# A change to a kernel

A Trainium2 kernel in raw Bass. Each change is traced through the code before it is run; then its result is given, and at the end why.

## The inputs

From the reference program:

~~~python
kernel_name = 'mk_gnn_ffn_d1_gnn_r8_0ffe34'
~~~

The reference program's inputs, by name, type and shape:

~~~text
x: float32 [6250, 256]
src: int32 [100000]
dst: int32 [100000]
L0_gnn_W: float32 [256, 256]
L0_gnn_att_src: float32 [8, 32]
L0_gnn_att_dst: float32 [8, 32]
L0_gnn_bias: float32 [256]
L0_gnn_ln_scale: float32 [256]
L0_gnn_ln_bias: float32 [256]
L0_ffn_W_gat: float32 [256, 16]
L0_ffn_att_src: float32 [4, 4]
L0_ffn_att_dst: float32 [4, 4]
L0_ffn_b_gat: float32 [16]
L0_ffn_ln_gamma: float32 [16]
L0_ffn_ln_beta: float32 [16]
L0_ffn_W1: float32 [4, 256, 512]
L0_ffn_b1: float32 [4, 512]
L0_ffn_W2: float32 [4, 512, 256]
L0_ffn_b2: float32 [4, 256]
L0_ffn_edge_index: int32 [2, 131072]
~~~

## The kernel

This version passes the check below. Parts that the changes do not touch are left out, as marked.

~~~python
import concourse.bass as bass
from concourse import mybir
from contextlib import ExitStack
N = 6250
T = 49
NP = T * 128
D = 256
BLK = 128
CH = 4
NSL = 4
SPREAD = 60.0
class Queue:
    def __init__(self, name, sem):
        self.name, self.sem, self.count, self.items, self.seen = name, sem, 0, [], {}
    def wait(self, *tokens):
        for tok in tokens:
            if tok is None:
                continue
            sem, value = tok
            if self.seen.get(id(sem), 0) >= value:
                continue
            self.seen[id(sem)] = value
            self.items.append(lambda eng, sem=sem, value=value: eng.wait_ge(sem, value))
    def do(self, fn, *waits):
        self.wait(*waits)
        self.count += 1
        self.items.append(lambda eng, fn=fn: fn(eng).then_inc(self.sem, 1))
        return (self.sem, self.count)
    def raw(self, fn, *waits):
        self.wait(*waits)
        self.items.append(lambda eng, fn=fn: fn(eng))
    def dma(self, fn, line, *waits):
        self.wait(*waits)
        line.count += 16
        self.items.append(lambda eng, fn=fn, sem=line.sem: fn(eng).then_inc(sem, 16))
        return (line.sem, line.count)
    def emit(self, eng):
        for item in self.items:
            item(eng)
class Line:
    def __init__(self, sem):
        self.sem, self.count = sem, 0
    def now(self):
        return (self.sem, self.count)
def build(nc, x_d, src_d, dst_d, W_d, as_d, ad_d, bias_d, lns_d, lnb_d, Wg_d, gas_d, gad_d, bg_d, gam_d, bet_d,
          W1_d, b1_d, W2_d, b2_d, ei_d, out_d, force=("unsorted",)):
    f32, i32, u32, i16, f16 = (mybir.dt.float32, mybir.dt.int32, mybir.dt.uint32, mybir.dt.int16, mybir.dt.float16)
    ALU = mybir.AluOpType
    ACT = mybir.ActivationFunctionType
    X = mybir.AxisListType.X
    ctx = ExitStack()
    with ctx:
        def sb(name, shape, dt=f32):
            return ctx.enter_context(nc.sbuf_tensor(name, shape, dt))
        def pb(name, shape, dt=f32):
            return ctx.enter_context(nc.psum_tensor(name, shape, dt))
        def sem(name):
            return ctx.enter_context(nc.semaphore(name))
        lines = []
        def line(name):
            lines.append(Line(sem(name)))
            return lines[-1]
        def queues(tag):
            return tuple(Queue(n, sem(f"q_{n}{tag}")) for n in ("dve", "act", "pe", "pool", "sp"))
        V, A, P, G, S = main = queues("")
        v, a, g, pe = nc.vector, nc.scalar, nc.gpsimd, nc.tensor
        ENG = {"dve": v, "act": a, "pe": pe, "pool": g, "sp": nc.sync}
        flags = sb("flags", [1, 16], i32)
        def when(index, ready, subs, ends):
            starts = [(q.sem, q.count) for q in main if q.count] + [ln.now() for ln in lines if ln.count and ln not in ends]
            finals = [(q.sem, q.count) for q in subs if q.count] + [ln.now() for ln in ends if ln.count]
            for mq, sq in zip(main, subs):
                taken, sq.items = sq.items, []
                def item(eng, taken=taken, name=sq.name):
                    reg = eng.alloc_register(f"flag{index}_{name}")
                    eng.wait_ge(*ready)
                    eng.load([reg], flags[0:1, index:index + 1])
                    with eng.If_ne(reg, 0):
                        for st in starts:
                            eng.wait_ge(*st)
                        for it in taken:
                            it(eng)
                        for fi in finals:
                            eng.wait_ge(*fi)
                    eng.free_register(reg)
                mq.items.append(item)
        class Graph:
            pass
        g1, g2 = Graph(), Graph()
        g1.n, g1.E, g1.J, g1.H, g1.C = 1, 100000, 782, 8, 32
        g2.n, g2.E, g2.J, g2.H, g2.C = 2, 131072, 1024, 4, 4
        for q in (g1, g2):
            q.F = q.H * q.C
            q.R = q.F + q.H
            q.NCH = -(-(-(-q.E // BLK) + T) // CH) * CH
            q.K = -(-q.NCH // BLK)
            q.table = nc.dram_tensor(f"table{q.n}", (NP, q.R), f32).ap()
            q.asrc = nc.dram_tensor(f"asrc{q.n}", (NP, q.H), f32).ap()
            q.tm_d = nc.dram_tensor(f"tm{q.n}", (2 * q.K * 128,), i16).ap()
            q.dl = sb(f"dl{q.n}", [128, q.NCH])
            q.tab = sb(f"tab{q.n}", [128, (T + 1) * 2 * q.H])
            q.tm = sb(f"tmr{q.n}", [1, 2 * q.K * 128], i16)
            q.cum = sb(f"cum{q.n}", [128, T])
            q.flagrow = sb(f"fr{q.n}", [1, 8])
        idx1f = sb("idx1", [128, 1664])
        g1.idx = idx1f[:, 0:g1.NCH].bitcast(u32)
        g2.idx = sb("idx2", [128, g2.NCH], u32)
        slots1 = nc.dram_tensor("slots1", (g1.NCH * BLK, 2), i32).ap()
        slots2 = nc.dram_tensor("slots2", (g2.NCH * BLK, 1), i32).ap()
        rowS_d = nc.dram_tensor("rowS", (g1.J, BLK), i32).ap()
        rowD_d = nc.dram_tensor("rowD", (g1.J, BLK), i32).ap()
        Y_d = nc.dram_tensor("Y", (NP, 4, D), f32).ap()
        big = sb("big", [128, (T + 1) * g1.R])
        x_f = sb("x_sb", [128, T * D])
        x_sb = x_f[:, :].rearrange("p (t d) -> p t d", d=D)
        acc1 = big[:, :].rearrange("p (t r) -> p t r", r=g1.R)
        acc2f = sb("acc2", [128, (T + 1) * g2.R])
        acc2 = acc2f[:, :].rearrange("p (t r) -> p t r", r=g2.R)
        xT = acc1
        early = sb("early", [128, 4608])
        def part(lo, n, dt=f32):
            ap = early[:, lo:lo + n]
            return ap if dt == f32 else ap.bitcast(dt)
        Wt = part(0, 512).rearrange("p (k d) -> p k d", k=2)
        attB = part(512, 512).rearrange("p (k d) -> p k d", k=2)
        fold = part(1024, 512).rearrange("p (k d) -> p k d", k=2)
        xn = part(1536, 512).rearrange("p (k d) -> p k d", k=2)
        xTb = part(2048, 512).rearrange("p (s k n) -> p s k n", s=2, k=2)
        hrow = part(2560, 528).rearrange("p (s r) -> p s r", s=2)
        Wx1 = part(3088, 544).rearrange("p (k d) -> p k d", k=2)
        biasB, lnsB, lnbB = part(3632, 256), part(3888, 256), part(4144, 256)
        Wx2 = sb("Wx2", [128, 2, 24])
        gatB = sb("gatB", [128, 2, 16])
        gB = sb("gB", [128, 3, 16])
        b2B = sb("b2B", [128, 4, D])
        b1c = sb("b1c", [128, 4, 4])
        iota = sb("iota", [128, 128])
        ident = sb("ident", [128, 128])
        tri = sb("tri", [128, 128])
        ones = sb("ones", [128, 128])
        pidx = sb("pidx", [128, 9])
        rmask = sb("rmask", [128, 1])
        epsc = sb("epsc", [128, 1])
        iota16 = sb("iota16", [128, g2.NCH], f16)
        cnt, tot, pre, nch, dd, off, junk = (sb(n, [128, T]) for n in ("cnt", "tot", "pre", "nch", "dd", "off", "junk"))
        nchi = sb("nchi", [128, T], i32)
        tcn = sb("tcn", [128, 9])
        t128 = sb("t128", [128, 9])
        tci = sb("tci", [128, 2, 9], i16)
        pair = sb("pair", [128, 9])
        pairu = sb("pairu", [128, 9], u32)
        small = sb("small", [128, 32])
        small4 = sb("small4", [128, 4 * T])
        PRE2 = 24
        pbank = [pb(f"pb{i}", [128, 512]) for i in range(8)]
        free = [None] * 8
        l_x, l_w, l_e1, l_e2 = (line(n) for n in ("l_x", "l_w", "l_e1", "l_e2"))
        def tmp(i, dt, n=1024):
            ap = big[:, i * 1024:i * 1024 + n]
            return ap.bitcast(dt) if dt != f32 else ap
        def xtmp(i, dt, n=1024):
            ap = x_f[:, i * 1024:i * 1024 + n]
            return ap.bitcast(dt) if dt != f32 else ap
# ... lines 164 to 168 left out
        for buf, ap, o in ((src1, src_d, 0), (dst1, dst_d, 0), (nxt1, dst_d, 1)):
# ... lines 170 to 172 left out
            S.dma(lambda e, buf=buf, ap=ap, o=o, n=n: e.dma_start(
                buf[127:128, 0:n], ap[o + 127 * J1:g1.E].rearrange("(p j) -> p j", p=1)), l_e1)
        edges1 = l_e1.now()
        t = V.do(lambda e: v.memset(x_sb[:, T - 1, :], 0.0))
        xv = x_d[0:48 * 128, :].rearrange("(t p) d -> p t d", p=128)
# ... lines 178 to 180 left out
        def load(dst, srcap, *waits):
            return S.dma(lambda e: e.dma_start(dst, srcap, allow_slow_non_contiguous=True), l_w, *waits)
# ... lines 183 to 194 left out
        load(gB[:, 2, :], bet_d.partition_broadcast(128))
        load(b2B[:, :, :].rearrange("p e d -> p (e d)"), b2_d.rearrange("e d -> (e d)").partition_broadcast(128))
        weights_in = load(b1c[:, :, :], b1_d.rearrange("e (f p) -> p e f", p=128))
        imp = dict(allow_small_or_imprecise_dtypes=True)
        t = G.do(lambda e: g.iota(iota[:, :], [[1, 128]], base=0, channel_multiplier=0, **imp))
# ... lines 200 to 209 left out
        def tiles_of(Vq, dstI, bI, bF, sc, ready, step=None):
            t = Vq.do(lambda e: v.tensor_scalar(bI, dstI, 7, None, ALU.logical_shift_right), ready)
            t = Vq.do(lambda e: v.tensor_copy(bF, bI), t)
            for b in range(T):
                t = Vq.do(lambda e, b=b: v.tensor_scalar(sc, bF, float(b), 0.0, ALU.is_equal, ALU.add,
                                                         accum_out=cnt[:, b:b + 1]), t)
                yield t
        def totals(Vq, Pq, ready, banks):
            t = Pq.do(lambda e: pe.matmul(pbank[banks[0]][:, 0:T], ones[:, :], cnt[:, :], start=True, stop=True), ready, consts,
                      free[banks[0]])
            t = Pq.do(lambda e: pe.matmul(pbank[banks[1]][:, 0:T], tri[:, :], cnt[:, :], start=True, stop=True), free[banks[1]])
            t = Vq.do(lambda e: v.tensor_copy(tot[:, :], pbank[banks[0]][:, 0:T]), t)
            return Vq.do(lambda e: v.tensor_copy(pre[:, :], pbank[banks[1]][:, 0:T]), t)
        def prefix(Vq, cum, n, ready):
            return Vq.do(lambda e: v.tensor_tensor_scan(cum, ones[:, 0:T], n, 0.0, ALU.mult, ALU.add), ready, consts)
        def shift7(Vq, out, in_, add, ready):
            t = Vq.do(lambda e: v.tensor_scalar(nchi[:, :], in_, float(add), None, ALU.add), ready)
            t = Vq.do(lambda e: v.tensor_scalar(nchi[:, :], nchi[:, :], 7, None, ALU.arith_shift_right), t)
            return Vq.do(lambda e: v.tensor_copy(out, nchi[:, :]), t)
        def padded_chunks(Vq, cum, ready):
            t = shift7(Vq, nch[:, :], tot[:, :], 127, ready)
            return prefix(Vq, cum, nch[:, :], t)
        def offsets(Vq, cum, ready):
            t = Vq.do(lambda e: v.tensor_tensor(off[:, :], cum, nch[:, :], ALU.subtract), ready)
            t = Vq.do(lambda e: v.tensor_scalar(off[:, :], off[:, :], 128.0, -1.0, ALU.mult, ALU.add), t)
            return Vq.do(lambda e: v.tensor_tensor(off[:, :], off[:, :], pre[:, :], ALU.add), t)
        def tile_map(q, Vq, Sq, tag, ready):
# ... lines 237 to 241 left out
            K = q.K
            Vq.do(lambda e: v.tensor_scalar(tci[:, 0, 0:K], tcn[:, 0:K], float(q.R), None, ALU.mult), t)
            t = Vq.do(lambda e: v.tensor_scalar(tci[:, 1, 0:K], tcn[:, 0:K], float(2 * q.H), None, ALU.mult))
            for w in range(2):
                for k in range(K):
                    Sq.dma(lambda e, w=w, k=k: e.dma_start(
                        q.tm_d[(w * K + k) * 128:(w * K + k + 1) * 128].rearrange("(p o) -> p o", o=1), tci[:, w, k:k + 1]), lt, t)
            Sq.dma(lambda e: e.dma_start(q.tm[:, :], q.tm_d.rearrange("(a n) -> a n", a=1)), ll, lt.now())
            return t, ll.now(), [lt, ll]
        def ranks(Vq, q, bF, mask, sc, pos, ready):
            J = q.J
            onesJ = ones[:, 0:1].broadcast_to([128, J])
            t = Vq.do(lambda e: v.memset(pos, float(2 ** 26)), ready)
            for b in range(T):
                t = Vq.do(lambda e, b=b: v.tensor_scalar(mask, bF, float(b), None, ALU.is_equal), t)
                yield t
                t = Vq.do(lambda e, b=b: v.tensor_tensor_scan(sc, onesJ, mask, off[:, b:b + 1], ALU.mult, ALU.add), t)
                yield t
                t = Vq.do(lambda e, b=b: v.copy_predicated(pos, mask, sc), t)
                yield t
        def run(gen):
            t = None
            for t in gen:
                pass
            return t
# ... lines 267 to 269 left out
        S.dma(lambda e: e.dma_start(rowD_d.rearrange("a b -> (a b)").rearrange("(p j) -> p j", p=128), dst1), l_row)
        rows_out = l_row.now()
        t = run(tiles_of(V, dst1, bI1, bF1, sc1, edges1))
        t = V.do(lambda e: v.scalar_tensor_tensor(sc1, dst1, 1.0, nxt1, ALU.mult, ALU.is_gt, accum_out=small[:, 0:1]), t)
# ... lines 274 to 296 left out
        for k in range(g1.K):
            for rb, rd in ((R1S, rowS_d), (R1D, rowD_d)):
                G.dma(lambda e, k=k, rb=rb, rd=rd: e.indirect_dma_start(
                    out=rb[:, k, :], out_offset=None, in_=rd,
                    in_offset=bass.IndirectOffsetOnAxis(ap=pairu[:, k:k + 1], axis=0)), l_blk, rows_out, t)
        blocks_in = l_blk.now()
        t = P.do(lambda e: pe.matmul(pbank[0][:, 64:65], ones[:, :], small[:, 0:1], start=True, stop=True), t)
        flag1 = V.do(lambda e: v.tensor_copy(flags[0:1, 0:1], pbank[0][0:1, 64:65]), t)
        if "unsorted" in force:
            flag1 = V.do(lambda e: v.memset(flags[0:1, 0:1], 1), flag1)
        free[0] = free[1] = flag1
        U = VU, AU, PU, GU, SU = queues("u")
# ... lines 309 to 318 left out
        payu = tmp(8, i32, 2 * 832).rearrange("p (n w) -> p n w", w=2)
        t = VU.do(lambda e: v.tensor_copy(payu[:, 0:J1, 0], src1), l_fu.now(), t)
        t = VU.do(lambda e: v.tensor_copy(payu[:, 0:J1, 1], dst1), t)
        for j in range(J1):
            GU.dma(lambda e, j=j: e.indirect_dma_start(
                out=slots1, out_offset=bass.IndirectOffsetOnAxis(ap=bI1.bitcast(u32)[:, j:j + 1], axis=0),
                in_=payu[:, j, :], in_offset=None, bounds_check=BLK * g1.NCH - 1, oob_is_err=False), l_su, t, l_fu.now())
        t, _, endu = tile_map(g1, VU, SU, "u", t)
        rawu = tmp(8, i32, 7 * 256).rearrange("p (k n w) -> p k n w", k=7, w=2)
        full = g1.NCH // 128
        SU.dma(lambda e: e.dma_start(rawu[:, 0:full, :, :].rearrange("p k n w -> p k (n w)"),
                                     slots1[0:full * 128 * 128, :].rearrange("(k p n) w -> p k (n w)", p=128, n=128)), l_ru,
               l_su.now())
        SU.dma(lambda e: e.dma_start(rawu[0:g1.NCH - full * 128, full, :, :].rearrange("p n w -> p (n w)"),
                                     slots1[full * 128 * 128:g1.NCH * 128, :].rearrange("(p n) w -> p (n w)", n=128)), l_ru,
               l_su.now())
        t = VU.do(lambda e: v.tensor_copy(R1S, rawu[:, :, :, 0]), l_ru.now(), t)
        VU.do(lambda e: v.tensor_copy(R1D, rawu[:, :, :, 1]), t)
        t = None
# ... lines 338 to 348 left out
        bst = sb("bst", [128, T, 6])
        mv1 = sb("mv1", [128, T, 2])
        rs1 = sb("rs1", [128, T])
        mv2 = sb("mv2", [128, T, 2])
        rs2 = sb("rs2", [128, T])
        nb1 = sb("nb1", [128, T])
        nb2 = sb("nb2", [128, T])
        asall = sb("asall", [128, T, 8])
        l_h = [line(f"l_h{i}") for i in range(2)]
        def stat(get, mv, i, ready):
            t = V.do(lambda e: v.bn_stats(bst[:, i, :], get), ready)
            return V.do(lambda e: v.bn_aggr(mv[:, i, :], bst[:, i, :]), t)
        def rstd(mv, rs, nb, lo, hi, ready):
            r = A.do(lambda e: a.activation(rs[:, lo:hi], mv[:, lo:hi, 1], ACT.Sqrt, bias=epsc[:, :]), ready, consts)
            t = V.do(lambda e: v.reciprocal(rs[:, lo:hi], rs[:, lo:hi]), r)
            if nb is None:
                return t
            return V.do(lambda e: v.scalar_tensor_tensor(nb[:, lo:hi], mv[:, lo:hi, 0], -1.0, rs[:, lo:hi], ALU.mult, ALU.mult), t)
        fst = {"tT": {}, "tw": {}, "cp": {}, "hc": {}, "mm": {}}
        def features(q, Wx, keep_T, i, rs, nb, ready, n0):
            M = q.F + 2 * q.H
            s = i % 2
            tT, tw, cp, hcp, mm = (fst[k] for k in ("tT", "tw", "cp", "hc", "mm"))
            n = n0 + i
            va = A.do(lambda e: a.activation(xn[:, s, :], x_sb[:, i, :], ACT.Identity, scale=rs[:, i:i + 1], bias=nb[:, i:i + 1]),
                      ready, tT.get(n - 2))
            for k in range(2):
                tT[n] = P.do(lambda e, k=k: pe.transpose(pbank[s][:, k * 128:k * 128 + 128], xn[:, s, k * 128:k * 128 + 128],
                                                         ident[:, :]), va, cp.get(n - 2, free[s]))
            dst = xT[:, i, 0:256].rearrange("p (k n) -> p k n", k=2) if keep_T else xTb[:, s, :, :]
            cp[n] = V.do(lambda e: v.tensor_copy(dst, pbank[s][:, 0:256].rearrange("p (k n) -> p k n", k=2)), tT[n], mm.get(n - 2))
            for k in range(2):
                mm[n] = P.do(lambda e, k=k: pe.matmul(pbank[2 + s][:, 0:M], dst[:, k, :], Wx[:, k, :], start=k == 0,
                                                      stop=k == 1), cp[n], folded, tw.get(n - 2, free[2 + s]))
            hc = A.do(lambda e: a.copy(hrow[:, s, 0:q.R], pbank[2 + s][:, 0:q.R]), mm[n], hcp.get(n - 2))
            if keep_T:
                V.do(lambda e: v.tensor_copy(acc2[:, i, :], pbank[2 + s][:, 0:q.R]), hc)
            else:
                V.do(lambda e: v.tensor_copy(asall[:, i, 0:q.H], pbank[2 + s][:, q.F:q.R]), hc)
            tw[n] = V.do(lambda e: v.tensor_copy(q.tab[:, 2 * q.H * i:2 * q.H * i + q.H], pbank[2 + s][:, q.R:q.R + q.H]))
            hcp[n] = S.dma(lambda e: e.dma_start(q.table[128 * i:128 * i + 128, :], hrow[:, s, 0:q.R]), l_h[s], hc)
            q.table_in = [hcp[n], hcp.get(n - 1)]
            return tw[n]
        def peaks(q, last, index):
            H = q.H
            b = 4
            t = V.do(lambda e: v.tensor_reduce(small[:, 0:H], asall[:, :, 0:H].rearrange("p t h -> p h t"), X, ALU.max), last)
            t = V.do(lambda e: v.tensor_reduce(small[:, H:2 * H], asall[:, :, 0:H].rearrange("p t h -> p h t"), X, ALU.min), t)
            t = V.do(lambda e: v.tensor_scalar(small[:, H:2 * H], small[:, H:2 * H], -1.0, None, ALU.mult), t)
            t = P.do(lambda e: pe.transpose(pbank[b][0:2 * H, 0:128], small[:, 0:2 * H], ident[:, :]), t, free[b])
            t = V.do(lambda e: v.tensor_reduce(small[0:2 * H, 16:17], pbank[b][0:2 * H, 0:128], X, ALU.max), t)
            t = V.do(lambda e: v.tensor_scalar(small[0:2 * H, 0:2 * H], ident[0:2 * H, 0:2 * H], small[0:2 * H, 16:17], None,
                                               ALU.mult), t)
            t = P.do(lambda e: pe.matmul(pbank[b][:, 128:128 + 2 * H], ones[0:2 * H, :], small[0:2 * H, 0:2 * H], start=True,
                                         stop=True), t)
            peak = t = V.do(lambda e: v.tensor_copy(q.peak[:, :], pbank[b][:, 128:128 + 2 * H]), t)
            t = V.do(lambda e: v.tensor_tensor(q.flagrow[:, 0:H], q.peak[0:1, 0:H], q.peak[0:1, H:2 * H], ALU.add), t)
            t = V.do(lambda e: v.tensor_reduce(small[0:1, 20:21], q.flagrow[:, 0:H], X, ALU.max), t)
            t = V.do(lambda e: v.tensor_scalar(flags[0:1, index:index + 1], small[0:1, 20:21], SPREAD, None, ALU.is_gt), t)
            if "spread" in force:
                t = V.do(lambda e: v.memset(flags[0:1, index:index + 1], 1), t)
            free[b] = t
            return peak, t
        def shift_table(q, ready, own):
            H = q.H
            tabv = q.tab[:, 0:T * 2 * H].rearrange("p (t w) -> p t w", t=T)
            peak, flag = peaks(q, ready, q.n)
            t = V.do(lambda e: v.tensor_copy(tabv[:, :, H:2 * H], q.peak[:, 0:H].unsqueeze(1).broadcast_to([128, T, H])), flag)
            t = V.do(lambda e: v.memset(q.tab[:, T * 2 * H:(T + 1) * 2 * H], 0.0), t)
            q.pending = (flag, own)
            return t
        def finish_shift(q):
            H = q.H
            tabv = q.tab[:, 0:T * 2 * H].rearrange("p (t w) -> p t w", t=T)
            t = V.do(lambda e: v.tensor_tensor(tabv[:, :, H:2 * H], tabv[:, :, H:2 * H], tabv[:, :, 0:H], ALU.add),
                     (V.sem, V.count))
            return V.do(lambda e: v.scalar_tensor_tensor(tabv[:, :, H:2 * H], tabv[:, :, H:2 * H], 0.2,
                                                         tabv[:, :, H:2 * H], ALU.mult, ALU.max), t)
        xs = {n: sem("x_" + n) for n in ("v", "p", "z", "m", "go_p", "end_p")}
        def true_peaks(q, ready):
            H, R = q.H, q.R
            flag, own = q.pending
            xd, xr = Sb[:, 0, 1, 0:1], Sb[:, 0, 1, 8:8 + H]
            rows = (big if q.n == 1 else early)[:, 0:q.NCH * H].rearrange("p (c h) -> p c h", h=H)
            Z = Sb[:, 1, 0, :]
            ZH = Gb[:, 1, :, :].rearrange("p c r -> p (c r)")[:, 0:H * 128].rearrange("p (h n) -> p h n", n=128)
            red = small[:, 0:H]
            tabv = q.tab[:, 0:T * 2 * H].rearrange("p (t w) -> p t w", t=T)
            W = queues(f"w{q.n}")
            l_ta, l_tg = line(f"l_ta{q.n}"), line(f"l_tg{q.n}")
            W[4].dma(lambda e: e.dma_start(q.asrc.rearrange("(t p) h -> p t h", p=128), asall[:, :, 0:H]), l_ta)
            for c in range(q.NCH):
                W[3].dma(lambda e, c=c: e.indirect_dma_start(
                    out=rows[:, c, :], out_offset=None, in_=q.asrc,
                    in_offset=bass.IndirectOffsetOnAxis(ap=q.idx[:, c:c + 1], axis=0)), l_tg, l_ta.now())
            when(q.n, ready, W, [l_ta, l_tg])
            def enter(eng):
                reg = eng.alloc_register(f"xf{q.n}")
                eng.load([reg], flags[0:1, q.n:q.n + 1])
                return reg
            def on_v(eng):
                reg = enter(eng)
                rt = eng.alloc_register(f"xt{q.n}")
                with eng.If_ne(reg, 0):
                    if own:
                        v.tensor_copy(tabv[:, :, H:2 * H], asall[:, :, 0:H]).then_inc(xs["m"], 1)
                    else:
                        v.memset(q.tab[:, :].rearrange("p (t w) -> p t w", w=2 * H)[:, :, H:2 * H], -1e30).then_inc(xs["m"], 1)
                    eng.wait_ge(xs["m"], 1)
                    eng.sem_clear(xs["m"])
                    with eng.Fori(0, q.NCH) as i:
                        iv = eng.snap(i, min_val=0, max_val=q.NCH - 1)
                        v.tensor_copy(xr, rows[:, bass.ds(iv, 1), :].rearrange("p c h -> p (c h)")).then_inc(xs["v"], 1)
                        v.tensor_copy(xd, q.dl[:, bass.ds(iv, 1)]).then_inc(xs["v"], 1)
                        eng.wait_ge(xs["v"], 2)
                        v.tensor_scalar(Z, iota[:, :], xd, None, ALU.is_equal).then_inc(xs["v"], 1)
                        eng.wait_ge(xs["v"], 3)
                        v.tensor_scalar(Z, Z, -1.0, 1e30, ALU.add, ALU.mult).then_inc(xs["v"], 1)
                        eng.wait_ge(xs["v"], 4)
                        v.tensor_tensor(ZH, Z.unsqueeze(1).broadcast_to([128, H, 128]),
                                        xr.unsqueeze(2).broadcast_to([128, H, 128]), ALU.add).then_inc(xs["v"], 1)
                        eng.wait_ge(xs["p"], H)
                        for w in range(H // 4):
                            v.tensor_reduce(red[:, 4 * w:4 * w + 4], pbank[w][:, :].rearrange("p (h n) -> p h n", n=128), X,
                                            ALU.max).then_inc(xs["z"], 1)
                        eng.wait_ge(xs["z"], H // 4)
                        eng.load([rt], q.tm[0:1, bass.ds(iv + q.K * 128, 1)])
                        o = q.tab[:, bass.ds(eng.snap(rt, min_val=0, max_val=T * 2 * H) + H, H)]
                        v.tensor_tensor(o, o, red, ALU.max).then_inc(xs["m"], 1)
                        eng.wait_ge(xs["m"], 1)
                        eng.wait_ge(xs["end_p"], 1)
                        for n in ("v", "p", "z", "m", "end_p"):
                            eng.sem_clear(xs[n])
                        eng.sem_inc(xs["go_p"], 1)
                eng.free_register(rt)
                eng.free_register(reg)
            def on_p(eng):
                reg = enter(eng)
                with eng.If_ne(reg, 0):
                    with eng.Fori(0, q.NCH) as i:
                        eng.wait_ge(xs["v"], 5)
                        for h in range(H):
                            pe.transpose(pbank[h // 4][:, 128 * (h % 4):128 * (h % 4) + 128], ZH[:, h, :],
                                         ident[:, :]).then_inc(xs["p"], 1)
                        eng.wait_ge(xs["p"], H)
                        eng.sem_inc(xs["end_p"], 1)
                        eng.wait_ge(xs["go_p"], 1)
                        eng.sem_clear(xs["go_p"])
                eng.free_register(reg)
            V.items.append(on_v)
            P.items.append(on_p)
        for q in (g1, g2):
            q.peak = sb(f"peak{q.n}", [128, 2 * q.H])
        Gb = sb("Gb", [128, NSL, CH, g1.R])
        Sb = sb("Sb", [128, NSL, CH, 128])
        STb = sb("STb", [128, 2, CH, 128])
        zb = sb("zb", [128, NSL, CH, 8])
        zc = sb("zc", [128, NSL, CH, 8])
        t = x_in
        for i in range(T):
            t = stat(x_sb[:, i, :], mv1, i, x_in)
        st1 = rstd(mv1, rs1, nb1, 0, T, t)
        for i in range(T):
            last = features(g1, Wx1, False, i, rs1, nb1, st1, 0)
        when(0, flag1, U, [l_fu, l_su, l_ru] + endu)
        tab1 = shift_table(g1, last, False)
        K1 = g1.K
        t = V.do(lambda e: v.tensor_scalar(t128[:, 0:K1], tcn[:, 0:K1], -128.0, None, ALU.mult), blocks_in)
        dF, sF, ok = tmp(3, f32, 896), tmp(4, f32, 896), tmp(5, f32, 896)
        dF3, sF3, ok3 = (z.rearrange("p (k n) -> p k n", n=128) for z in (dF, sF, ok))
        for k in range(K1):
# ... lines 520 to 537 left out
        zero1 = V.do(lambda e: v.memset(big[:, :], 0.0), ready1)
        g1.tab_in = tab1
        def edge_pass(q, accf, Gt, lg, start, idx_in, dl_in, banks, fill, lo, hi, Q, tag):
            V, A, P, G, S = Q
            H, C, R, F = q.H, q.C, q.R, q.F
# ... lines 543 to 547 left out
            def alloc(e, nm):
                regs[nm] = [e.alloc_register(f"{nm}{tag}_{k}") for k in range(8 if nm == "dvr" else 4)]
            def rel(e, nm):
                for r in regs[nm]:
                    e.free_register(r)
            P.raw(lambda e: alloc(e, "per"))
            V.raw(lambda e: alloc(e, "dvr"))
            def g_gather(i):
                s = i % NSL
                for k in range(CH):
                    c = i * CH + k
                    gat[i] = G.dma(lambda e, k=k, s=s, c=c: e.indirect_dma_start(
                        out=Gt[s][:, k, :], out_offset=None, in_=q.table,
                        in_offset=bass.IndirectOffsetOnAxis(ap=q.idx[:, c:c + 1], axis=0)),
                        lg[s], agg.get(i - NSL), idx_in, *q.table_in)
            def v_onehot(i):
                s = i % NSL
                sd[i] = V.do(lambda e: v.tensor_tensor(Sb[:, s, :, :], iota[:, :].unsqueeze(1).broadcast_to([128, CH, 128]),
                                                       q.dl[:, i * CH:i * CH + CH].unsqueeze(2).broadcast_to([128, CH, 128]),
                                                       ALU.is_equal), agg.get(i - NSL), dl_in)
            def p_transpose(i):
                s = i % NSL
                for k in range(CH):
                    trp[i] = P.do(lambda e, k=k: pe.transpose(pbank[bT][:, k * 128:k * 128 + 128], Sb[:, s, k, :], ident[:, :]),
                                  sd[i], stc.get(i - 1, free[bT]))
            def a_stcopy(i):
                s = i % 2
                stc[i] = A.do(lambda e: a.copy(STb[:, s, :, :].rearrange("p c n -> p (c n)"), pbank[bT][:, :]), trp[i],
                              adg.get(i - 2))
            def p_adst(i):
                s = i % 2
                P.raw(lambda e: e.load(regs["per"], q.tm[0:1, q.K * 128 + i * CH:q.K * 128 + i * CH + CH]), *q.tm_in)
                for k in range(CH):
                    adg[i] = P.do(lambda e, k=k: pe.matmul(
                        pbank[bD][:, k * 16:k * 16 + 2 * H], STb[:, s, k, :],
                        q.tab[:, bass.ds(e.snap(regs["per"][k], min_val=0, max_val=T * 2 * H), 2 * H)], start=True, stop=True),
                        stc[i], q.tab_in, z3.get(i - 1, free[bD]))
            def v_score(i):
                s = i % NSL
                pv = pbank[bD][:, 0:64].rearrange("p (c w) -> p c w", w=16)
                t = V.do(lambda e: v.tensor_tensor(ar[s], Gt[s][:, :, F:R], pv[:, :, 0:H], ALU.add), adg[i], gat[i])
                t = V.do(lambda e: v.scalar_tensor_tensor(ar[s], ar[s], 0.2, ar[s], ALU.mult, ALU.max), t)
                z3[i] = V.do(lambda e: v.tensor_tensor(zt[s], ar[s], pv[:, :, H:2 * H], ALU.subtract), t, wex.get(i - NSL))
            def a_exp(i):
                s = i % NSL
                wex[i] = A.do(lambda e: a.activation(Gt[s][:, :, F:R], zt[s], ACT.Exp), z3[i])
            def v_message(c):
                i, k = divmod(c, CH)
                s = i % NSL
                hv = Gt[s][:, k, 0:F].rearrange("p (h c) -> p h c", c=C)
                msg[c] = V.do(lambda e: v.tensor_tensor(hv, hv, Gt[s][:, k, F:R].unsqueeze(2).broadcast_to([128, H, C]),
                                                        ALU.mult), wex[i])
            def p_sum(c):
                i, k = divmod(c, CH)
                s, b = i % NSL, bA[c % len(bA)]
                agg[i] = sm[c] = P.do(lambda e: pe.matmul(pbank[b][:, 0:R], Sb[:, s, k, :], Gt[s][:, k, :], start=True, stop=True),
                                      msg[c], add.get(c - len(bA), free[b]))
            def v_add(c):
                i, k = divmod(c, CH)
                b, rg = bA[c % len(bA)], 4 * (i % 2)
                if k == 0:
                    V.raw(lambda e: e.load(regs["dvr"][rg:rg + 4], q.tm[0:1, c:c + CH]), *q.tm_in)
                def f(e):
                    o = accf[:, bass.ds(e.snap(regs["dvr"][rg + k], min_val=0, max_val=T * R), R)]
                    return v.tensor_tensor(o, o, pbank[b][:, 0:R], ALU.add)
                add[c] = V.do(f, sm[c], add.get(c - 1, start))
            LAG = len(bA) - 1
# ... lines 615 to 644 left out
        XP = 512
        JP = J2 - XP
# ... lines 647 to 651 left out
        NB = 3
        hiF, loF, laneF, winF = bF2, sc2, pos2, xtmp(0, f32)
        addr2 = g2.dl[:, 0:1024].bitcast(i32)
        l_f2, l_s2, l_r2 = line("l_f2"), line("l_s2"), line("l_r2")
        S.dma(lambda e: e.dma_start(src2, ei_d[0, :].rearrange("(p j) -> p j", j=J2)), l_e2, x_free)
        S.dma(lambda e: e.dma_start(dst2, ei_d[1, :].rearrange("(p j) -> p j", j=J2)), l_e2)
        edges2 = l_e2.now()
        st = {}
        def sort2():
# ... lines 661 to 702 left out
            for j in range(JP):
# ... lines 704 to 710 left out
                for w in range(2):
                    for b, c0, c1 in segs:
                        used[j] = P.do(lambda e, w=w, b=b, c0=c0, c1=c1, n=n, j=j: pe.matmul(
                            pbank[b][:, 0:c1 - c0], Av[n][:, w, :], Bv[n][:, c0:c1], start=(j == 0 and w == 0),
                            stop=(j == JP - 1 and w == 1)), ta, free[b] if j == 0 else None)
                yield
            for b in (5, 6, 7):
                free[b] = used[JP - 1]
            st["sorted"] = used[JP - 1]
        SECT = list(range(204, g2.NCH // CH, 8)) + [g2.NCH // CH]
        scat = {"j": JP}
        def scatter2(n):
            for _ in range(n):
                j = scat["j"]
                if j >= J2:
                    return
                scat["j"] += 1
                G.dma(lambda e, j=j: e.indirect_dma_start(
                    out=slots2, out_offset=bass.IndirectOffsetOnAxis(ap=addr2.bitcast(u32)[:, j:j + 1], axis=0),
                    in_=src2[:, j:j + 1], in_offset=None, bounds_check=BLK * NC2 - 1, oob_is_err=False),
                    l_s2, st["addr"], l_f2.now())
        filler = sort2()
        state = {"done": False}
        NG1 = g1.NCH // CH
        def fill1(i):
            if not state["done"]:
                try:
                    next(filler)
                except StopIteration:
                    state["done"] = True
            if "addr" in st:
                st["n"] = st.get("n", 0) + 1
                if st["n"] > 24 and st["n"] % 4 == 0:
                    scatter2(1)
        lg1 = [line(f"l_g{i}") for i in range(NSL)]
        Gt1 = [Gb[:, s, :, :] for s in range(NSL)]
        done1 = edge_pass(g1, big, Gt1, lg1, zero1, ready1, ready1, (0, 1, (2, 3, 4)), fill1, 0, NG1, main, "a")
        for _ in filler:
            pass
        scatter2(J2)
        xin2 = {}
        t = V.do(lambda e: v.memset(x_sb[:, T - 1, :], 0.0), st["sorted"])
        l_x2s = [line(f"l_x2_{k}") for k in range(5)]
        for k in range(4):
            xin2[k] = S.dma(lambda e, k=k: e.dma_start(x_sb[:, 12 * k:12 * k + 12, :], xv[:, 12 * k:12 * k + 12, :]), l_x2s[k],
                            st["sorted"], st["loF"], l_f2.now())
        xin2[4] = S.dma(lambda e: e.dma_start(x_sb[0:N - 48 * 128, 48, :], x_d[48 * 128:N, :]), l_x2s[4], t)
        rec = sb("rec", [128, T, 8])
        t = V.do(lambda e: v.tensor_scalar(rec[:, :, :], acc1[:, 0:T, 256:264], 1e-16, None, ALU.add), done1)
        rect = V.do(lambda e: v.reciprocal(rec[:, :, :], rec[:, :, :]), t)
        ue, us, sta = {}, {}, {}
        def fin_a(i):
            s = i % 2
            u = acc1[:, i, 0:256]
            uh = u.rearrange("p (h c) -> p h c", c=32)
            xa = A.do(lambda e: a.activation(xn[:, s, :], x_sb[:, i, :], ACT.Identity, scale=rs1[:, i:i + 1], bias=nb1[:, i:i + 1]),
                      xin2[i // 12], ue.get(i - 2))
            t1 = V.do(lambda e: v.tensor_tensor(uh, uh, rec[:, i, :].unsqueeze(2).broadcast_to([128, 8, 32]), ALU.mult), rect)
            t1 = V.do(lambda e: v.tensor_tensor(u, u, biasB, ALU.add), t1)
            t1 = V.do(lambda e: v.tensor_tensor(u, u, xn[:, s, :], ALU.add), t1, xa)
            ue[i] = A.do(lambda e: a.activation(fold[:, s, :], u, ACT.Exp), t1, us.get(i - 2))
        def fin_b(i):
            s = i % 2
            u = acc1[:, i, 0:256]
            t0 = V.do(lambda e: v.tensor_scalar(fold[:, s, :], fold[:, s, :], 1.0, -1.0, ALU.min, ALU.add), ue[i])
            us[i] = V.do(lambda e: v.scalar_tensor_tensor(u, u, 0.0, fold[:, s, :], ALU.max, ALU.add), t0)
            sta[i] = stat(u, mv2, i, us[i])
        for i in range(T + 1):
            if i < T:
                fin_a(i)
            if i:
                fin_b(i - 1)
        lnr = rstd(mv2, rs2, None, 0, T, sta[T - 1])
        mv3 = mv1
        rs3, nb3 = rs1, nb1
        BT = 13
        r3 = {}
        for i in range(T + BT):
            if i < T:
                u = acc1[:, i, 0:256]
                t = V.do(lambda e, i=i, u=u: v.tensor_scalar(u, u, mv2[:, i, 0:1], rs2[:, i:i + 1], ALU.subtract, ALU.mult), lnr)
                t = V.do(lambda e, u=u: v.tensor_tensor(u, u, lnsB, ALU.mult), t)
                t = V.do(lambda e, u=u: v.tensor_tensor(u, u, lnbB, ALU.add), t)
                t = V.do(lambda e, i=i, u=u: v.tensor_tensor(x_sb[:, i, :], x_sb[:, i, :], u, ALU.add), t)
                if i == T - 1:
                    t = V.do(lambda e: v.tensor_scalar(x_sb[:, T - 1, :], x_sb[:, T - 1, :], rmask[:, :], None, ALU.mult), t)
                t = stat(x_sb[:, i, :], mv3, i, t)
                if i % BT == BT - 1 or i == T - 1:
                    lo = i // BT * BT
                    r3[i // BT] = rstd(mv3, rs3, nb3, lo, i + 1, t)
            if i >= BT:
                last2 = features(g2, Wx2, True, i - BT, rs3, nb3, r3[(i - BT) // BT], 100)
        featdone = [last2, (P.sem, P.count), (A.sem, A.count), l_h[0].now(), l_h[1].now()]
        xTdone = (V.sem, V.count)
        rawS = idx1f[:, 0:NC2].bitcast(i32)
        rawP = Gb[:, :, :, :].rearrange("p s c r -> p (s c r)")[:, 0:NC2].bitcast(i32)
        raw2_in = S.dma(lambda e: e.dma_start(rawS, slots2.rearrange("(p c) o -> p (c o)", p=128)), l_r2, l_s2.now(), l_f2.now(),
                        done1)
        for b, c0, c1 in ((5, 0, 512), (6, 512, 1024), (7, 1024, NC2)):
            t = V.do(lambda e, b=b, c0=c0, c1=c1: v.tensor_scalar(rawP[:, c0:c1], pbank[b][:, 0:c1 - c0], 1024.0, None, ALU.mult),
                     st["sorted"], done1)
            free[b] = t
        t = V.do(lambda e: v.tensor_tensor(rawP, rawP, rawS, ALU.add), t, raw2_in)
        t2 = V.do(lambda e: v.tensor_scalar(rawS, rawP, 8191, None, ALU.bitwise_and), t)
        t = V.do(lambda e: v.tensor_scalar(rawP, rawP, 13, None, ALU.logical_shift_right), t)
        t2 = V.do(lambda e: v.tensor_scalar(g2.idx[:, :], rawS, -1.0, float(N), ALU.mult, ALU.add), t2)
        ready2 = V.do(lambda e: v.tensor_scalar(g2.dl[:, :], rawP, -1.0, 128.0, ALU.mult, ALU.add), t)
        t = V.do(lambda e: v.tensor_copy(asall[:, :, 0:4], acc2[:, 0:T, 16:20]), last2)
        shift_table(g2, t, True)
        true_peaks(g2, g2.pending[0])
        g2.tab_in = finish_shift(g2)
        tab2 = g2.tab[:, 0:T * 8].rearrange("p (t w) -> p t w", t=T)
        zo = small4[:, :].rearrange("p (t h) -> p t h", h=4)
        t = V.do(lambda e: v.tensor_tensor(zo, acc2[:, 0:T, 16:20], tab2[:, :, 0:4], ALU.add), g2.tab_in)
        t = V.do(lambda e: v.scalar_tensor_tensor(zo, zo, 0.2, zo, ALU.mult, ALU.max), t)
        t = V.do(lambda e: v.tensor_tensor(zo, zo, tab2[:, :, 4:8], ALU.subtract), t)
        t = A.do(lambda e: a.activation(acc2[:, 0:T, 16:20], zo, ACT.Exp), t)
        for h in range(4):
            tt = V.do(lambda e, h=h: v.tensor_tensor(acc2[:, 0:T, 4 * h:4 * h + 4], acc2[:, 0:T, 4 * h:4 * h + 4],
                                                     acc2[:, 0:T, 16 + h:17 + h].broadcast_to([128, T, 4]), ALU.mult), t)
        start2 = V.do(lambda e: v.memset(acc2[:, T, :], 0.0), tt)
        W1s = early[:, 0:2048].rearrange("p (w k f) -> p w k f", w=2, k=2)
        W2s = early[:, 2048:4096].rearrange("p (w f d) -> p w f d", w=2, f=4)
        Gt2 = [early[:, 4096 + 80 * s:4096 + 80 * s + 80].rearrange("p (c r) -> p c r", r=20) for s in range(NSL)]
        hh = Gb[:, :, :, :].rearrange("p s c r -> p (s c r)")[:, 0:4096].rearrange("p (s f n) -> p s f n", s=2, f=4)
        Yb = idx1f[:, 0:1536].rearrange("p (s t d) -> p s t d", s=3, t=2)
        l_w1 = [line(f"l_w1{i}") for i in range(2)]
        l_y = [line(f"l_y{i}") for i in range(3)]
        groups = [(4 * i, 4) for i in range(12)] + [(48, 1)]
        blk = [(ei, gi) for ei in range(4) for gi in range(13)]
        use1, use2, wl, gel, mm2 = {}, {}, {}, {}, {}
        ffn = {"n1": 0, "n2": 0, "ny": 0}
        def wload(ei):
            s = ei % 2
            S.dma(lambda e: e.dma_start(W1s[:, s, :, :], W1_d[ei].rearrange("(k p) f -> p k f", p=128)), l_w1[s],
                  use1.get(ei - 2), g2.tab_in, *featdone)
            wl[ei] = S.dma(lambda e: e.dma_start(W2s[:, s, :, :], W2_d[ei].rearrange("(f p) d -> p f d", p=128)), l_w1[s],
                           use2.get(ei - 2))
        def up(bi):
            ei, gi = blk[bi]
            t0, nt = groups[gi]
            s, w = bi % 2, ei % 2
            for f in range(4):
                b = 5 + ffn["n1"] % 2
                ffn["n1"] += 1
                for k in range(2):
                    p = P.do(lambda e, k=k, f=f, b=b: pe.matmul(
                        pbank[b][:, 0:nt * 128], W1s[:, w, k, f * 128:f * 128 + 128],
                        xT[:, t0:t0 + nt, k * 128:k * 128 + 128], start=k == 0, stop=k == 1), wl[ei], free[b], xTdone)
                    if nt == 4 and k == 0:
                        yield
                gel[(bi, f)] = free[b] = A.do(lambda e, f=f, b=b: a.activation(hh[:, s, f, 0:nt * 128], pbank[b][:, 0:nt * 128],
                                                                               ACT.Gelu, bias=b1c[:, ei, f:f + 1]),
                                              p, mm2.get(bi - 2), start2)
                use1[ei] = p
                yield
        yslot = {}
        def down(bi):
            ei, gi = blk[bi]
            t0, nt = groups[gi]
            s, w = bi % 2, ei % 2
            for j in range(nt):
                ti = t0 + j
                b = (4, 7)[ffn["n2"] % 2]
                ffn["n2"] += 1
                for f in range(4):
                    p = P.do(lambda e, f=f, b=b, j=j: pe.matmul(pbank[b][:, 0:D], hh[:, s, f, j * 128:j * 128 + 128],
                                                                W2s[:, w, f, :], start=f == 0, stop=f == 3),
                             gel[(bi, f)], free[b])
                mm2[bi] = use2[ei] = p
                sl = ffn["ny"] % 3
                free[b] = V.do(lambda e, b=b, sl=sl, j=j: v.tensor_tensor(Yb[:, sl, j % 2, :], pbank[b][:, 0:D], b2B[:, ei, :],
                                                                          ALU.add), p, yslot.get(sl))
                if j % 2 or nt == 1:
                    n = 1 if nt == 1 else 2
                    yslot[sl] = S.dma(lambda e, sl=sl, ti=ti, n=n: e.dma_start(
                        Y_d[(ti - n + 1) * 128:(ti + 1) * 128, ei, :].rearrange("(t p) d -> p t d", p=128), Yb[:, sl, 0:n, :]),
                        l_y[sl], free[b])
                    ffn["ny"] += 1
                yield
        def experts():
            wload(0)
            wload(1)
            yield from up(0)
            for bi in range(len(blk)):
                gens = [up(bi + 1)] if bi + 1 < len(blk) else []
                gens.append(down(bi))
                while gens:
                    for gn in list(gens):
                        try:
                            next(gn)
                            yield
                        except StopIteration:
                            gens.remove(gn)
                if blk[bi][1] == 12 and blk[bi][0] + 2 < 4:
                    wload(blk[bi][0] + 2)
        fgen = experts()
        fst2 = {"n": 0, "done": False}
        def fill2(i):
            fst2["n"] += 1
            if not fst2["done"]:
                try:
                    next(fgen)
                except StopIteration:
                    fst2["done"] = True
        for _ in range(PRE2):
            fill2(0)
        lg2 = [line(f"l_gg{i}") for i in range(NSL)]
        done2 = edge_pass(g2, acc2f, Gt2, lg2, start2, ready2, ready2, (0, 1, (2, 3)), fill2, 0, SECT[0], main, "b")
        for _ in fgen:
            pass
        Z = queues("z")
        lgz = [line(f"l_gz{i}") for i in range(NSL)]
        for n in range(len(SECT) - 1):
# ... lines 925 to 927 left out
            when(4 + n, st["tails"], Z, lgz)
        done2 = (V.sem, V.count)
        late = STb[:, :, :, :].rearrange("p s c n -> p (s c n)")
        late2 = Sb[:, :, :, :].rearrange("p s c n -> p (s c n)")
        hk = late[:, 0:784].rearrange("p (t c) -> p t c", t=T)
# ... lines 933 to 936 left out
        m1, ct = late2[:, 1372:1421], late2[:, 1421:1470]
        t = V.do(lambda e: v.tensor_scalar(r1, acc2[:, 0:T, 16:20], 1e-16, None, ALU.add), done2, (P.sem, P.count))
        t = V.do(lambda e: v.reciprocal(r1, r1), t)
        for h in range(4):
            tt = V.do(lambda e, h=h: v.tensor_tensor(hk[:, :, 4 * h:4 * h + 4], acc2[:, 0:T, 4 * h:4 * h + 4],
                                                     r1[:, :, h:h + 1].broadcast_to([128, T, 4]), ALU.mult), t)
        def bc16(ap):
            return ap.unsqueeze(1).broadcast_to([128, T, 16])
        def col(ap, n):
            return ap.unsqueeze(2).broadcast_to([128, T, n])
# ... lines 947 to 978 left out
        NY = 6
        Yr = big[:, 0:NY * 2048].rearrange("p (s t e d) -> p s t e d", s=NY, t=2, e=4)
        l_yr = [line(f"l_yr{i}") for i in range(NY)]
        l_o = line("l_o")
        ffn_end = (P.sem, P.count)
        ydone = [z.now() for z in l_y]
        con = {}
        def yload(n):
            s = n % NY
            k = 1 if n == 24 else 2
            con[("in", n)] = S.dma(lambda e: e.dma_start(Yr[:, s, 0:k, :, :].rearrange("p t e d -> p t (e d)"),
                                                         Y_d[256 * n:256 * n + 128 * k, :, :].rearrange("(t p) e d -> p t (e d)", p=128)),
                                   l_yr[s], con.get(("out", n - NY)), ffn_end, *ydone)
        for n in range(NY):
            yload(n)
        for n in range(25):
# ... lines 995 to 1003 left out
            if n < 24:
                S.dma(lambda e, n=n: e.dma_start(out_d[n * 256:n * 256 + 256, :].rearrange("(t p) d -> p t d", p=128),
                                                 x_sb[:, 2 * n:2 * n + 2, :]), l_o, t)
            else:
                S.dma(lambda e: e.dma_start(out_d[48 * 128:N, :], x_sb[0:N - 48 * 128, 48, :]), l_o, t)
            if n + NY < 25:
                yload(n + NY)
        S.wait(l_o.now())
        block = ctx.enter_context(nc.Block())
        @block.sync
        def _(e):
            S.emit(e)
        @block.scalar
        def _(e):
            A.emit(e)
        @block.vector
        def _(e):
            V.emit(e)
        @block.tensor
        def _(e):
            P.emit(e)
        @block.gpsimd
        def _(e):
            G.emit(e)
_INS = ['x', 'src', 'dst', 'L0_gnn_W', 'L0_gnn_att_src', 'L0_gnn_att_dst', 'L0_gnn_bias', 'L0_gnn_ln_scale',
        'L0_gnn_ln_bias', 'L0_ffn_W_gat', 'L0_ffn_att_src', 'L0_ffn_att_dst', 'L0_ffn_b_gat', 'L0_ffn_ln_gamma',
        'L0_ffn_ln_beta', 'L0_ffn_W1', 'L0_ffn_b1', 'L0_ffn_W2', 'L0_ffn_b2', 'L0_ffn_edge_index']
def kernel(**inputs):
# ... lines 1032 to 1037 left out
    for name in _INS:
        a = _np.ascontiguousarray(inputs[name])
        arrays[f"in_{name}_dram"] = a
        args.append(nc.dram_tensor(f"in_{name}_dram", a.shape, _mybir.dt.from_np(a.dtype), kind="ExternalInput").ap())
    args.append(nc.dram_tensor("out_0_dram", (N, D), _mybir.dt.float32, kind="ExternalOutput").ap())
# ... lines 1043 to 1046 left out
~~~

## The check

Each version is built for the chip and then run in the instruction-level simulator with its race detector on. The run must end, and the outputs must be finite and agree with the reference within bounds. A version can fail by a data race, a semaphore race, a deadlock, NaN or inf, wrong values, a read of memory that it has not written, or a refusal by the build. The simulator fills memory that was never written with NaN and refuses most reads of bytes that still belong to an earlier tile. The race detector takes semaphore waits and drains, with what follows from them, as order. Queue order serves between TensorE's matmuls and transposes, except in the row-tile case below; on another engine it does not order a compute instruction's write after an earlier compute instruction's read, whatever the distance. It also counts as data races, when nothing orders them, two engines on one PSUM bank and 32-partition quadrant, reads included; two matmuls from different row tiles of one tiling mode into one bank and quadrant; and two Pool instructions in which different Q7 cores both read or both write the same 16 partitions, the cores being counted from each operand's start partition. A wait on an engine's compute instruction covers its earlier compute instructions. Most reads of SBUF or PSUM bytes last written under another tensor's name are refused, padding included.

## Change 1, to the kernel above

~~~diff
--- before.py
+++ after.py
@@ -43,7 +43,7 @@
     def now(self):
         return (self.sem, self.count)
 def build(nc, x_d, src_d, dst_d, W_d, as_d, ad_d, bias_d, lns_d, lnb_d, Wg_d, gas_d, gad_d, bg_d, gam_d, bet_d,
-          W1_d, b1_d, W2_d, b2_d, ei_d, out_d, force=("unsorted",)):
+          W1_d, b1_d, W2_d, b2_d, ei_d, out_d, force=("spread",)):
     f32, i32, u32, i16, f16 = (mybir.dt.float32, mybir.dt.int32, mybir.dt.uint32, mybir.dt.int16, mybir.dt.float16)
     ALU = mybir.AluOpType
     ACT = mybir.ActivationFunctionType
@@ -56,7 +56,7 @@
             return ctx.enter_context(nc.psum_tensor(name, shape, dt))
         def sem(name):
             return ctx.enter_context(nc.semaphore(name))
-        lines = []
+        lines, conditional = [], []
         def line(name):
             lines.append(Line(sem(name)))
             return lines[-1]
@@ -67,7 +67,8 @@
         ENG = {"dve": v, "act": a, "pe": pe, "pool": g, "sp": nc.sync}
         flags = sb("flags", [1, 16], i32)
         def when(index, ready, subs, ends):
-            starts = [(q.sem, q.count) for q in main if q.count] + [ln.now() for ln in lines if ln.count and ln not in ends]
+            conditional.extend(ends)
+            starts = [(q.sem, q.count) for q in main if q.count] + [ln.now() for ln in lines if ln.count and ln not in conditional]
             finals = [(q.sem, q.count) for q in subs if q.count] + [ln.now() for ln in ends if ln.count]
             for mq, sq in zip(main, subs):
                 taken, sq.items = sq.items, []
@@ -431,7 +432,7 @@
             xd, xr = Sb[:, 0, 1, 0:1], Sb[:, 0, 1, 8:8 + H]
             rows = (big if q.n == 1 else early)[:, 0:q.NCH * H].rearrange("p (c h) -> p c h", h=H)
             Z = Sb[:, 1, 0, :]
-            ZH = Gb[:, 1, :, :].rearrange("p c r -> p (c r)")[:, 0:H * 128].rearrange("p (h n) -> p h n", n=128)
+            ZH = STb[:, :, :, :].rearrange("p s c n -> p (s c n)")[:, 0:H * 128].rearrange("p (h n) -> p h n", n=128)
             red = small[:, 0:H]
             tabv = q.tab[:, 0:T * 2 * H].rearrange("p (t w) -> p t w", t=T)
             W = queues(f"w{q.n}")
~~~

### Trace

1. Hunks in order.
- `force=("spread",)`: flags[0] is no longer forced to 1; `peaks` forces flags[q.n], so flags[2] becomes 1 for g2, and flags[1] for g1.
- `lines, conditional = [], []`: a Python list only.
- `when`: earlier conditional lines leave `starts`.
- `ZH` moves from Gb slot 1 to STb, as columns 0:H*128.

2. Is a `when` wait unreachable if the unsorted body is skipped? `conditional.extend(ends)` runs first, so l_fu, l_su, l_ru and endu are absent from later `starts`. If the body does run, every engine takes `for fi in finals: eng.wait_ge(*fi)` inside it, so later work is still ordered. The subs' queue semaphores never enter `starts`, which uses `main`. No deadlock here.

3. Does ZH fit in STb? STb holds 2*4*128 = 1024 floats per partition; g1 needs 8*128 = 1024, g2 needs 512. In an edge pass ACT writes STb after `trp[i]`, a PE instruction behind `on_p` in the PE queue. A wait on it covers the earlier PE reads. Before g2's loop, the V and P items of `when` wait for all main counts, so pass a's `adg` reads are finished. The new home is clean.

4. Handshake of `on_v`/`on_p`, g2, H=4. Trip 0: xr and xd raise v to 2, Z to 3, Z again to 4, ZH to 5. PE waits v>=5, issues 4 transposes, p=4, then end_p=1. V waits p>=4, reduces bank 0 (z=1), waits z>=1, updates the tab, waits m>=1 and end_p>=1, clears five semaphores and increments go_p. PE waits go_p and clears it. Trip 538 and trip 1075 repeat this from zeros. PE's v wait precedes end_p, so the clear of v follows it; the next go_p increment follows the next end_p, hence the clear. PE cannot overwrite bank 0 before the reduce, which precedes go_p. Semaphores and PSUM close.

5. Values: Z is 0 or -1e30; padding dl=128 gives all -1e30. For g2, `own` seeds the maximum with asall and row T remains 0, so max(0,-1e30)=0. Transposing against ident stays finite. `finish_shift` runs on V after the m wait. No NaN follows.

6. Who writes `rows`, and who may overwrite it during the loop? For g2, `rows` is `early[:, 0:q.NCH * H]`. NCH: 131072/128 = 1024, plus 49 = 1073, rounded up to 1076. 1076*4 = 4304, so rows covers early[0:4304]. The gathers on l_tg complete before any engine leaves the `when` body.

7. `wload` writes early[0:4096], but waits on `g2.tab_in`, the V token of `finish_shift`, which comes after the loop. That closes W1s and W2s. ACT's first Exp and Gelu wait on later V tokens too.

8. `Gt2` is the other user: `early[:, 4096 + 80 * s:4096 + 80 * s + 80]`. Slot 0 is 4096:4176, slot 1 4176:4256, slot 2 4256:4336. All three overlap rows[4096:4304], which is c = 1024 to 1075. Does a gather into them wait for V's loop?

9. `g_gather` lists its waits: `agg.get(i - NSL), idx_in, *q.table_in`. For i=0 to 2, `agg.get(-4..-2)` is None. The call `edge_pass(g2, acc2f, Gt2, lg2, start2, ready2, ready2, ...)` makes idx_in = ready2, a V instruction issued before `shift_table`; table_in is l_h tokens. The start token, start2, is used in `v_add`, not here. All those tokens are met before the g2 loop begins.

10. Pool's own path: its `when(2)` item waits for starts and finals, meaning l_ta and its own l_tg gathers, then ends. `on_v` and `on_p` are appended to V and P only. Pool therefore reaches pass b's gathers while V is at its first trips of 1076, with `v.tensor_copy(xr, rows[:, bass.ds(iv, 1), :]...)` still to read c=1024 and up. The DMA writes to slot 0 have no semaphore path from those reads. The Trainium skill says the engines run independently and order only through semaphores.

11. Left out in `edge_pass`: the setup before `alloc` and the scheduling after `LAG`. An unseen Pool wait there cannot be examined; the printed waits supply none. The g1 counterpart gathers into Gb, while its rows lie in big and ZH now lies in STb, so that pair is apart.

12. Ranking: the WAR/RAW conflict on early[4096:4304] between V's rows reads and pass b's Pool gathers is met on every schedule once flags[2]=1. Damaged maxima in the last chunks would be only a consequence. The forecast is a data race.

Verdict before the run: it fails with a data race (chance of passing: 12 in 100).

### Result

The version failed with a data race.

~~~text
RaceCondition: Single-core race (core 0)
READ(early) without proper synchronization with prior op WRITE(early) that updates l_gg0 to 16, but this READ only waited on l_gg0 >= 0. The prior op is SDMA packets on SWDGE queue 0 (qPoolDynamic) engines 0,1,2,3,4,5,6,7,8,9,10,11,12,13,14,15 (#3266 on engine 0).
Prior Instruction I-72959 :  PL DMACopy out=[dt.float32@early_set+4096:[[4608, 128], [1, 20]]] in=[dt.float32@table2_set:[[20, 6272], [1, 20]], dt.uint32@idx2_set:[[1076, 128], [1, 1]], R[Pool_last_index_72957]] queue=qPoolDynamic mode=Copy oob_is_err=True cce_op=AluOpType.bypass single_packet=False ant_dge_precooked=False  update:S[l_gg0]+=16
Current Instruction I-19247 : DVE TensorCopy out=[dt.float32@Sb_set+136:[[2048, 128], [1, 4]]] in=[dt.float32@early_set:R[DVE_tmp_19252][[4608, 128], [1, 4]]]  update:S[x_v]++1
~~~

## Trying a fix

Steps 8 to 10 found it: the message's write to `early_set+4096`, counted on `l_gg0`, is pass b's slot 0 gather, and I-19247 is `on_v`'s copy from `rows` to `xr`. A repair must hold `g_gather` until `finish_shift`; `g2.tab_in` as `idx_in` covers slots 0 to 2.

~~~diff
--- before.py
+++ after.py
@@ -918,5 +918,5 @@
             fill2(0)
         lg2 = [line(f"l_gg{i}") for i in range(NSL)]
-        done2 = edge_pass(g2, acc2f, Gt2, lg2, start2, ready2, ready2, (0, 1, (2, 3)), fill2, 0, SECT[0], main, "b")
+        done2 = edge_pass(g2, acc2f, Gt2, lg2, start2, g2.tab_in, ready2, (0, 1, (2, 3)), fill2, 0, SECT[0], main, "b")
         for _ in fgen:
             pass
~~~

`g2.tab_in` is counted on the vector queue after the loop, whose last wait on `xs["m"]` follows every read of `rows`, and it is later than `ready2`, so indices stay covered. Nothing on the vector queue up to it needs pass b's gathers, so no cycle arises, and no memory is added. What remains is a fault in the left-out lines or in values after the loop, neither yet shown by a run; a pass is likely. Chance of passing: 85 in 100.

The patched version passed the check.

The pass confirms that holding pass b's gathers for `finish_shift` removes the reported race; it does not test the ordering on a chip, where the patched version was not run. The patch cures the fault and keeps every line of the change. It gives up the overlap of those gathers with the loop, slot 3 included, though that slot lies clear of `rows`. The try says that a repair must hold `g_gather` until `finish_shift`; that is too strong, since columns clear of `rows` for slots 0 to 2, if memory has room for them, would part the two as well.

## Why change 1 failed

The deciding rule is the check's own: only semaphore waits and drains, with what follows from them, give order here, so a buffer's next writer on another queue must be ordered, by its own wait or through other waits, after the last read: a token of that read will do or, where the read is a compute instruction, a token of a later compute instruction on its engine. A slot's first gather has no earlier use in its own pass to wait for.

Before the change the same overlap stood unordered. `force` left flags[2] to the data, so the loop body was likely skipped; the change forces it to run.

A chip could be harmed too: the Trainium skill's architecture overview says that engines run in parallel and synchronize only through semaphores, so table rows could replace scores before V reads them (not run).

The trace in hindsight. The forecast was right. Step 9 decided it, by listing the gather's waits and finding none later than the loop; steps 6 and 8 supplied the overlap, and their column counts recount correctly. Step 11 left open an unseen Pool wait in the omitted part of `edge_pass`; the reported race shows that none ordered this pair. That V is "at its first trips" in step 10 is a guess about timing, which the race does not need. The semaphore handshake and the ZH move, closed in steps 3 and 4, stand unchanged in the patched version, which passed.

To carry over. When a change forces a conditional block to run, list every buffer it reads that a later phase reuses, and check that the later phase's first writes to it, on each engine or DMA queue that makes them, are ordered by waits, direct or through others, after the block's last read of that buffer, since first-trip slot waits may be None.
